# A change to a kernel

A Trainium2 kernel in raw Bass. Each change is traced through the code before it is run; then its result is given, and at the end why.

## The inputs

From the reference program:

~~~python
kernel_name = 'mk_gps_d2_gnn_r16_9e2c30'
~~~

The reference program's inputs, by name, type and shape:

~~~text
x: float32 [3125, 256]
src: int32 [100000]
dst: int32 [100000]
L0_gnn_Wq: float32 [2, 256, 256]
L0_gnn_Wk: float32 [2, 256, 256]
L0_gnn_Wv: float32 [2, 256, 256]
L0_gnn_Wo: float32 [2, 256, 256]
L0_gnn_ln_g: float32 [2, 256]
L0_gnn_ln_b: float32 [2, 256]
L0_gnn_w1: float32 [256, 1024]
L0_gnn_b1: float32 [1024]
L0_gnn_w2: float32 [1024, 256]
L0_gnn_b2: float32 [256]
L0_mix_w_qkv: float32 [768, 256, 5]
L0_mix_bn_gamma: float32 [768]
L0_mix_bn_beta: float32 [768]
L0_mix_w_dw: float32 [768, 1, 5]
L0_mix_w_pw: float32 [768, 32, 1]
L0_mix_w_res: float32 [256, 512, 1]
L0_mix_b_res: float32 [256]
L0_ffn_attention_mask: float32 [8, 1, 1, 256]
L0_ffn_wr: float32 [256, 1]
L0_ffn_br: float32 [1]
L0_ffn_w1: float32 [256, 1024]
L0_ffn_b1: float32 [1024]
L0_ffn_w2: float32 [1024, 256]
L0_ffn_b2: float32 [256]
L1_gnn_W: float32 [256, 256]
L1_mix_Wq: float32 [4, 256, 256]
L1_mix_Wk: float32 [4, 256, 256]
L1_mix_Wv: float32 [4, 256, 256]
L1_mix_Wo: float32 [4, 256, 256]
L1_mix_bo: float32 [4, 256]
L1_mix_ln1_g: float32 [4, 256]
L1_mix_ln1_b: float32 [4, 256]
L1_mix_W1: float32 [4, 256, 1024]
L1_mix_b1: float32 [4, 1024]
L1_mix_W2: float32 [4, 1024, 256]
L1_mix_b2: float32 [4, 256]
L1_mix_ln2_g: float32 [4, 256]
L1_mix_ln2_b: float32 [4, 256]
L1_ffn_W_gat: float32 [256, 16]
L1_ffn_att_src: float32 [4, 4]
L1_ffn_att_dst: float32 [4, 4]
L1_ffn_b_gat: float32 [16]
L1_ffn_ln_gamma: float32 [16]
L1_ffn_ln_beta: float32 [16]
L1_ffn_W1: float32 [4, 256, 512]
L1_ffn_b1: float32 [4, 512]
L1_ffn_W2: float32 [4, 512, 256]
L1_ffn_b2: float32 [4, 256]
L1_ffn_edge_index: int32 [2, 65536]
~~~

## The kernel

This version passes the check below. Parts that the changes do not touch are left out, as marked.

~~~python
from contextlib import ExitStack, contextmanager
import math
import numpy as np
import concourse.bass as bass
from concourse import mybir
F32 = mybir.dt.float32
I32 = mybir.dt.int32
BF16 = mybir.dt.bfloat16
ALU = mybir.AluOpType
ACT = mybir.ActivationFunctionType
AX = mybir.AxisListType.X
N, D, E = 3125, 256, 100000
P = 125
NT = N // P
EP = 128
ET = 784
NV = 816
LIVE = ET + NT - 1
HEADS, DK = 8, 32
ROW = 2 * D
WIDE = HEADS * (DK + 1) + 1
GG = 4
GROUPS = LIVE // GG
NOWHERE = 4095
BIG = 1.0e30
SLOTS = 4
TAIL = 112
EC = 65536 // 128
LOWS, HIGHS, WINDOWS, LAST = 64, 49, 25, 3135
SPLIT = 24
TILES, CHUNKS, PAD = 544, 32, 4095 << 12
# ... lines 32 to 34 left out
TABLE = 46
# ... lines 36 to 72 left out
def hold(eng, sem, value):
    eng.wait_ge(sem, value)
    if not isinstance(value, int):
        eng.sem_inc(HELD[str(eng.engine)], 1)
# ... lines 77 to 79 left out
def before(eng, sem, t, unit=1, more=0, light=False):
    (eng.wait_ge if light else hold_on(eng))(sem, (t + 1) * unit + more)
def this(eng, sem, t, unit=1, more=0, light=False):
# ... lines 83 to 85 left out
class Steps:
    def __init__(self, eng, sem, t=None, per=0):
        self.eng, self.sem, self.t, self.per, self.n = eng, sem, t, per, 0
    def __call__(self, ins):
        self.n += 1
        ins.then_inc(self.sem, 1)
        hold(self.eng, self.sem, self.n if self.t is None else self.t * self.per + self.n)
# ... lines 93 to 96 left out
def setup(nc, ctx):
    g = Names()
    arena = ctx.enter_context(nc.sbuf_tensor("arena", [128, 39104], F32))
# ... lines 100 to 117 left out
    g.pe_steer, g.act_steer, g.wide_steer = steer[0:1, :], steer[32:33, :], steer[64:65, 0:NV]
# ... lines 119 to 134 left out
    g.places = view(38400, E2 // 128).bitcast(I32)
# ... lines 136 to 151 left out
    for e in (nc.sync, nc.scalar, nc.vector, nc.gpsimd, nc.tensor):
        HELD[str(e.engine)] = nc.alloc_semaphore("held_" + str(e.engine).split(".")[-1])
# ... lines 154 to 182 left out
            step = Steps(dve, s["step"])
# ... lines 184 to 196 left out
def plan_visits(nc, g, src, dst, d, x, low, first_weights):
    VC = 8
    VP = NV // VC
# ... lines 200 to 202 left out
    at = [0]
# ... lines 204 to 225 left out
    wn = v(3 * VC, VP)
# ... lines 227 to 240 left out
    with phase(nc, g, "loaded", "iotas", "step", "key_ready", "key_stored", "key_back", "tau_ready", "gathered",
# ... lines 242 to 244 left out
        def _(pool):
# ... lines 246 to 251 left out
            for c in range(VC):
                at = bass.IndirectOffsetOnAxis(taui[:, c:c + 1], 0)
# ... lines 254 to 298 left out
        def _(dve):
            step = Steps(dve, s["step"])
# ... lines 301 to 315 left out
            V.tensor_copy(low.key, low.low_i).then_inc(s["keyed"], 1)
            dve.wait_ge(s["keyed"], 1)
            low.counted(V, s["counted"], 0, 10)
            dve.wait_ge(s["key_back"], 16)
            for c in range(VC):
                step(V.tensor_scalar(junk[:, 0:ET - 1], keyrow[:, 0:ET - 1], vf[:, c:c + 1], 0.0, ALU.is_lt, ALU.add,
                                     accum_out=tau[:, c:c + 1]))
            V.tensor_copy(taui, tau).then_inc(s["tau_ready"], 1)
            step(V.tensor_tensor(w, vf, tau, ALU.subtract))
# ... lines 325 to 331 stand in the diff
            dve.wait_ge(s["tau_ready"], 2)
            step(V.tensor_scalar(steers[:, 0:VC], wi, SLOTS - 1, 9, ALU.bitwise_and, ALU.logical_shift_left))
            step(V.tensor_scalar(steers[:, VC:3 * VC], wni[:, 0:2 * VC], SLOTS - 1, 9, ALU.bitwise_and, ALU.logical_shift_left))
            step(V.tensor_copy(steers[:, 4 * VC:5 * VC], wni[:, 2 * VC:3 * VC]))
            V.tensor_scalar(steers[:, 3 * VC:4 * VC], wi, 8, None, ALU.logical_shift_left).then_inc(s["tau_ready"], 1)
            low.counted(V, s["counted"], 10, SPLIT)
            low.pack(V, step)
            dve.wait_ge(s["gathered"], 32 * VC)
            step(V.tensor_copy(sf, gs))
# ... lines 341 to 374 left out
        def _(pe):
# ... lines 376 to 380 left out
            for c in range(VC):
# ... lines 382 to 384 left out
                bank = g.ps[:, 2 * (c % 2), 0:512]
                nc.tensor.transpose(bank[:, 0:VP], sf[:, a:b], g.ident[0:VP, 0:VP])
                nc.tensor.transpose(bank[:, 256:256 + VP], rel[:, a:b], g.ident[0:VP, 0:VP]).then_inc(s["turned"], 1)
            low.add_up(nc.tensor)
def load_steers(nc, g, d, pool, done):
    nc.gpsimd.dma_start(g.wide_steer, d.steer[4:5, :]).then_inc(done, 16)
    for n, row in enumerate((g.pe_steer, g.act_steer)):
# ... lines 392 to 395 left out
def layernorm(nc, g, x, out, gamma=None, beta=None, side=None, counted=False):
    O3 = None if out is None else out.rearrange("p (t n) -> p t n", t=NT)
    mean, var, rstd, shift = (g.stat[:, k * NT:(k + 1) * NT] for k in range(4))
# ... lines 399 to 401 left out
    half = 0 if gamma is not None else 15
    with phase(nc, g, "step", "counted", "var_ready", "std_ready", "ready", "scaled", "loaded", "side_a", "side_b") as (block, s):
        if side:
            side(block, s)
        if gamma is not None:
# ... lines 407 to 411 left out
        def _(dve):
            step = Steps(dve, s["step"])
# ... lines 414 to 420 left out
            step(V.tensor_tensor(shift, P3[:, :, 1], P3[:, :, 4], ALU.subtract))
            step(V.tensor_scalar(mean, mean, 0.5, None, ALU.mult))
            step(V.tensor_tensor(var, P3[:, :, 2], P3[:, :, 5], ALU.add))
            step(V.tensor_tensor(shift, shift, shift, ALU.mult))
            V.scalar_tensor_tensor(var, shift, D / 4.0, var, ALU.mult, ALU.add).then_inc(s["var_ready"], 1)
            dve.wait_ge(s["std_ready"], 1)
            step(V.reciprocal(rstd, std))
            V.scalar_tensor_tensor(shift, mean, -1.0, rstd, ALU.mult, ALU.mult).then_inc(s["ready"], 1)
            dve.wait_ge(s["ready"], 1)
            if out is None:
                return
            if gamma is not None:
# ... lines 433 to 439 left out
            with dve.Fori(0, half // 5) as i:
                for n in range(5):
                    t = i * 5 + n
                    V.tensor_scalar(col(out, t, D), col(x, t, D), col(rstd, t), col(shift, t), ALU.mult,
                                    ALU.add).then_inc(s["scaled"], 1)
        @block.scalar
        def _(act):
# ... lines 447 to 449 left out
            if out is None:
                return
            with act.Fori(0, (NT - half) // 5) as i:
                for n in range(5):
                    t = i * 5 + (half + n)
                    nc.scalar.activation(col(out, t, D), col(x, t, D), ACT.Identity, bias=col(shift, t),
# ... lines 456 to 462 left out
def tile_pass(nc, g, src, nk, outs, loads, finish, scale=None, shift=None, affine=None, hidden=None, bias=False, tables=None,
              row=None, side=None, weave=None, ready=(), unroll=False, home=None, after_put=None, also=None, stats=None):
    home = home or g
# ... lines 466 to 480 left out
    with phase(nc, g, "loaded", "staged", "turned", "fetched", "up_a", "up_b", "act_a", "act_b", "down",
# ... lines 482 to 485 left out
        def _(sp):
            for dst, dram in loads:
                sp.dma_start(dst, dram, allow_slow_non_contiguous=True).then_inc(s["loaded"], 16)
            if tables:
                n = 16 * len(tables)
                written = (s["written_a"], s["written_b"])
                for q in written:
                    sp.sem_inc(q, n)
                def put(t, u):
# ... lines 495 to 497 left out
                    for dram, rows in tables:
                        sp.dma_start(dram[bass.ds(t * P, P), :], rows[u]).then_inc(written[u], 16)
# ... lines 500 to 511 left out
        def _(act):
            act.sem_inc(s["staged"], 1)
            act.sem_inc(s["act_a"], 1)
            act.sem_inc(s["act_b"], 1)
            if also:
                act.sem_inc(s["taken"], 2)
            def stage(t, u):
                kw = {} if scale is None else {"scale": col(scale, t)}
                if shift is not None:
# ... lines 521 to 553 left out
        def _(pe):
            pe.sem_inc(s["turned"], 1)
            pe.sem_inc(s["up_a"], 1)
            pe.sem_inc(s["up_b"], 1)
            pe.sem_inc(s["down"], 1)
# ... lines 559 to 600 left out
        def _(dve):
            dve.sem_inc(s["fetched"], 1)
            dve.sem_inc(s["stored"], 1)
# ... lines 604 to 631 left out
                split_bias(nc, g, Steps(dve, s["step"])).then_inc(s["bias"], 2)
# ... lines 633 to 637 left out
    V, (hi, rest, mid) = nc.vector, g.bias_parts
# ... lines 639 to 646 left out
def pair_pass(nc, g, src, H, func, finish, ready, scale=None, shift=None, affine=None, side=None, weave=None,
# ... lines 648 to 667 left out
    with phase(nc, g, "staged", "turned", "fetched", "up", "act", "down", "kept", "side_a", "side_b", "step", "bias") as (block, s):
# ... lines 669 to 695 left out
        def _(pe):
            places = Places(weave.sum_pair if weave else None)
# ... lines 698 to 734 left out
        def _(dve):
            places = Places(weave.add_pair if weave else None)
# ... lines 737 to 750 left out
            split_bias(nc, g, Steps(dve, s["step"])).then_inc(s["bias"], 1)
# ... lines 752 to 763 left out
class Scatter:
    BATCH = 8
    def __init__(self, nc, rows, places, values):
        self.nc, self.rows, self.places, self.values = nc, rows.rearrange("(n o) -> n o", o=1), places, values
# ... lines 768 to 773 left out
    def send(self, pool, first, count):
        B = self.BATCH
# ... lines 776 to 793 left out
        self.base, self.places, self.values = EC - TAIL, at[:, 0:TAIL].bitcast(I32), at[:, TAIL:2 * TAIL].bitcast(I32)
# ... lines 795 to 820 left out
class Ranking:
    def __init__(self, nc, g, at, buckets, windows):
# ... lines 823 to 832 left out
        self.count, self.first, self.through = (g.view(at + 128 + 64 * n, 64) for n in range(3))
        self.size, self.size_i, self.end, self.low = (g.view(at + 320 + 32 * n, 32) for n in range(4))
        self.floor = g.view(at + 448, 1)
        self.ran, self.marked, self.added = (nc.alloc_semaphore(f"{n}_{buckets}") for n in ("ran", "marked", "added"))
# ... lines 837 to 841 left out
    def counted(self, V, sem, first=0, last=None):
# ... lines 843 to 902 left out
class RankByLow(Ranking):
# ... lines 904 to 942 left out
    def add_up(self, pe):
        for b in range(LOWS):
            pe.wait_ge(self.marked, b + 1)
            pe.matmul(self.sum, self.g.ident[:, :], self.marks[b % 2], start=(b == 0), stop=(b == LOWS - 1)).then_inc(self.added, 1)
class RankByHigh(Ranking):
    def __init__(self, nc, g, d, scatter):
# ... lines 949 to 951 left out
        self.counts, self.summed, self.steps = (nc.alloc_semaphore(f"high_{n}") for n in ("counts", "summed", "steps"))
# ... lines 953 to 963 left out
                step = Steps(dve, s["step"])
# ... lines 965 to 972 left out
    def add_up(self, V, b):
        V.wait_ge(self.marked, b + 1)
        if b:
            V.wait_ge(self.added, b)
        V.tensor_tensor(self.place, self.place, self.marks[b % 2], ALU.add).then_inc(self.added, 1)
# ... lines 978 to 981 left out
    def add_pair(self, t, place):
        V, q = self.nc.vector, 3 * t + place
# ... lines 984 to 988 left out
        n, places = q - 29, 44
# ... lines 990 to 1037 left out
def mix(nc, g, d, xn, x, w_qkv, gamma, beta, w_dw, w_pw, w_res, b_res, scatter, next_weights):
# ... lines 1039 to 1056 left out
            step = Steps(dve, s["step"])
# ... lines 1058 to 1074 left out
    with phase(nc, g, "staged", "turned", "fetched", "made", "kept", "kept_c") as (block, s):
# ... lines 1076 to 1078 left out
        def _(act):
# ... lines 1080 to 1088 left out
            for i, (t, n) in enumerate(pairs):
# ... lines 1090 to 1092 left out
                nc.scalar.copy(H3[:, 4:6, t * P:(t + n) * P], made[i % 2][2][:, :, 0:n * P]).then_inc(s["kept_c"], 1)
# ... lines 1094 to 1140 left out
    with phase(nc, g, "loaded", "zeroed", "placed", "step", "means", "squares", "rooted", "ready", "done") as (block, s):
        scatter.beside(42)(block, s)
        @block.sync
        def _(sp):
# ... lines 1145 to 1148 left out
            sp.wait_ge(s["zeroed"], 1)
# ... lines 1150 to 1166 left out
        def _(dve):
            V = nc.vector
            step = Steps(dve, s["step"])
            V.memset(g.w1[:, 0:MIX], 0.0).then_inc(s["zeroed"], 1)
# ... lines 1171 to 1186 left out
    with ExitStack() as ctx:
# ... lines 1188 to 1196 left out
        with phase(nc, g, "taken", "turned", "sq1", "nn1", "scaled", "sq3", "nn3", "out_ready",
# ... lines 1198 to 1210 left out
            def _(pe):
                for q in (s["turned"], s["oturned"], s["made"]):
                    pe.sem_inc(q, 1)
# ... lines 1214 to 1242 left out
            def _(act):
                for q in (s["sq1"], s["nn1"], s["sq3"], s["nn3"], s["ofetched"], s["taken"]):
                    act.sem_inc(q, 1)
                def take(t, u):
                    two_before(act, s["turned"], t)
                    nc.scalar.copy(hjT[u], H3[:, :, bass.ds(t * P, P)]).then_inc(s["taken"], 1)
# ... lines 1249 to 1255 left out
                def last(t, u):
                    norm(t, u, 2, "out_ready", num[u], g.o[:, 0:512])
                    this(act, s["oturned"], t)
                    nc.scalar.copy(oT[u], psO[u]).then_inc(s["ofetched"], 1)
# ... lines 1260 to 1272 left out
            def _(dve):
                V = nc.vector
                for q in (s["scaled"], s["out_ready"], s["kept"]):
                    dve.sem_inc(q, 1)
# ... lines 1277 to 1280 left out
                def rescale(t, u):
                    step = Steps(dve, s["step2"], t, 3)
                    this(dve, s["nn1"], t)
                    norm_factor(V, step, nn[u][:, 6:7], nn[u][:, 1:2], ATANH_MAX)
                    step.end()
                    f = nn[u][:, 6:7]
                    c3, q, k, v, _, _ = views(u)
                    raw = psC[u].rearrange("p (g c) -> p g c", g=16)
                    V.tensor_scalar(c3[:, :, 0:64], raw[:, :, 0:64], f, 0.0, ALU.mult, ALU.max)
                    V.tensor_scalar(v, raw[:, :, 64:96], f, None, ALU.mult).then_inc(s["scaled"], 1)
                    this(dve, s["scaled"], t)
# ... lines 1292 to 1308 left out
                def slot(t, u, behind, ahead, ahead2):
                    rescale(t, u)
# ... lines 1311 to 1336 left out
            step = Steps(dve, s["step"])
# ... lines 1338 to 1356 left out
            program(nc.vector, Steps(dve, s["step"]))
def graph_attention_layer(nc, g, d, Wo, gam, bet, upcoming, scatter, first):
# ... lines 1359 to 1383 left out
        step = Steps(V, marks["cut"], t, 3)
# ... lines 1385 to 1390 left out
    def keep_rows(S, t, u):
        S.copy(rows[u][:, 0:D], ps[1][u])
        return S.copy(rows[u][:, D:ROW], ps[2][u])
# ... lines 1394 to 1396 left out
    S3 = g.sums.rearrange("p (t c) -> p t c", c=WIDE)
    S4 = S3[:, :, 0:WIDE - 1].rearrange("p t (h c) -> p t h c", c=DK + 1)
    z = g.ht[0:P, 0:NT * HEADS].rearrange("p (t h) -> p t h", h=HEADS)
    with phase(nc, g, "step", "counted", "rooted") as (block, s):
# ... lines 1401 to 1413 left out
        def _(dve):
            V = nc.vector
            step = Steps(dve, s["step"])
            if first:
                step(V.tensor_scalar(g.coef[:, 0:NT], S3[:, :, WIDE - 1], 0.0, None, ALU.is_gt))
                V.tensor_scalar(g.coef[:, NT:2 * NT], S3[:, :, WIDE - 1], 1.0, None, ALU.max).then_inc(s["counted"], 1)
# ... lines 1420 to 1433 left out
    add = add_into(down, g.h, g.unit)
# ... lines 1435 to 1439 left out
        at = scatter.take(count)
# ... lines 1441 to 1450 left out
def edge_attention(nc, g, d):
    RG, LAG, VB = 10, 6, 16
    NB = NV // VB
    SG = VB // GG
# ... lines 1455 to 1459 left out
    ms = [g.view(37610, GG * WIDE).rearrange("p (j c) -> p j c", c=WIDE),
          g.h1[:, 0:GG * WIDE].rearrange("p (j c) -> p j c", c=WIDE)]
# ... lines 1462 to 1479 left out
    zeros = cat[0:P, 1328:1464].bitcast(BF16)
    def heads(m):
        return m[:, :, 0:WIDE - 1].rearrange("p j (h c) -> p j h c", c=DK + 1)
    flat = g.ps.rearrange("p b n -> p (b n)")
    psQ = flat[:, 2048:2048 + GG * D]
    psF = g.ps[0:P, 7, 500:508]
    psX = g.ps[:, 7, 0:EP]
    psC = g.ps[0:HEADS, 7, 128:160]
    psS = g.ps[:, 7, 160:196]
# ... lines 1489 to 1495 stand in the diff
        linked = [s[f"linked{c}"] for c in range(2)]
        @block.gpsimd
        def _(pool):
            for k in range(GROUPS):
                if k >= RG:
                    pool.wait_ge(s["weighed"], k - RG + 1)
                for j in range(GG):
                    v = k * GG + j
                    nc.gpsimd.indirect_dma_start(ring[k % RG][:, j, :], None, d.kv,
                                                 bass.IndirectOffsetOnAxis(g.srcv[:, v:v + 1], 0)).then_inc(got[k % RG], 16)
        @block.sync
        def _(sp):
            for b in range(NB):
                if b >= 4:
                    sp.wait_ge(s["picked"], SG * (b - 3))
                    sp.wait_ge(s["carried"], b - 3)
                sp.dma_start(ohT[b % 4], d.rel[b * VB * EP:(b + 1) * VB * EP].partition_broadcast(P)).then_inc(rel[b % 4], 16)
                if b >= 2:
                    sp.wait_ge(s["shifted"], b - 1)
                sp.dma_start(link[b % 2], d.link[b * VB:(b + 1) * VB, :].unsqueeze(1)
                             .to_broadcast([VB, HEADS, EP + 1])).then_inc(linked[b % 2], 16)
                for n in range(2):
                    sp.dma_start(conn[b % 2][:, n * VB:(n + 1) * VB],
                                 d.conn[n, b * VB:(b + 1) * VB].partition_broadcast(HEADS)).then_inc(linked[b % 2], 16)
        @block.vector
        def _(dve):
            V = nc.vector
            chain = Steps(dve, s["chain"])
            V.memset(zeros, 0.0)
            V.memset(spread, 0.0)
            V.memset(ms[0][:, :, WIDE - 1:WIDE], 1.0)
            V.memset(ms[1][:, :, WIDE - 1:WIDE], 1.0).then_inc(s["set"], 1)
            dve.wait_ge(s["set"], 1)
            chain(V.memset(spread[:, 0:1], -BIG))
            chain(V.memset(spread[:, 33:34], -BIG))
# ... lines 1531 to 1545 stand in the diff
                    dve.wait_ge(s["turned"], b - 1)
                dve.wait_ge(s["multiplied"], k + 1)
                V.tensor_reduce(score[b % 2][:, at:at + GG * HEADS], pr.rearrange("p (m c) -> p m c", c=DK), AX,
                                ALU.add).then_inc(s["reduced"], 1)
            def hot(k):
                if k >= 2:
                    dve.wait_ge(s["summed"], 1 + GG * (k - 1))
                wide = [EP, GG, P]
                V.tensor_tensor(oh[k % 2].rearrange("p (j n) -> p j n", j=GG), g.iota[:, 0:P].unsqueeze(1).to_broadcast(wide),
                                g.relv[:, k * GG:(k + 1) * GG].unsqueeze(2).to_broadcast(wide), ALU.is_equal).then_inc(s["hot"], 1)
            def weigh(k):
                b, at = k // SG, (k % SG) * GG * HEADS
                dve.wait_ge(s["weights"], b + 1)
                if k >= 2:
                    dve.wait_ge(s["summed"], 1 + GG * (k - 1))
                a = weight[:, at:at + GG * HEADS].rearrange("p (j h) -> p j h", j=GG)
                V.tensor_tensor(heads(ms[k % 2])[:, :, :, 0:DK],
                                ring[k % RG][:, :, D:ROW].rearrange("p j (h c) -> p j h c", c=DK),
                                a.unsqueeze(3).to_broadcast([EP, GG, HEADS, DK]), ALU.mult).then_inc(s["weighed"], 1)
            def local_ends(b):
# ... lines 1566 to 1570 left out
                V.tensor_tensor(ends, local[:, EP - 1:EP + 1].unsqueeze(2).to_broadcast([128, 2, VB]),
                                g.own_visit.unsqueeze(1).to_broadcast([128, 2, VB]), ALU.mult).then_inc(s["ended"], 1)
            def carry(b):
                L, C = link[b % 2], conn[b % 2]
                V.tensor_scalar(first_row, ohT[b % 4][:, 0:1], SCALE, None, ALU.mult)
                dve.wait_ge(s["crossed"], b + 1)
                if b:
                    chain(V.tensor_copy(spread[:, 0:1], spread[:, VB:VB + 1]))
                V.tensor_tensor_scan(spread[:, 1:VB + 1], C[:, 0:VB], psC[:, 0:VB], spread[:, 0:1], ALU.add, ALU.max)
                chain(V.tensor_tensor_scan(spread[:, 17:33][:, ::-1], C[:, VB:2 * VB][:, ::-1], psC[:, VB:2 * VB][:, ::-1], -BIG,
                                           ALU.add, ALU.max))
                chain(V.tensor_scalar(best, spread[:, 17:18], L[0:HEADS, 0:1], spread[:, 0:1], ALU.add, ALU.max))
                chain(V.tensor_tensor(drop, spread[:, 0:1], best, ALU.subtract))
                V.tensor_scalar(drops, g.ident[0:HEADS, 0:HEADS], drop, None, ALU.mult).then_inc(s["carried"], 1)
            def shift(b):
                L = link[b % 2]
                dve.wait_ge(s["selected"], b + 1)
                chain(V.tensor_tensor(picked_ends, psS.rearrange("p (n j) -> p n j", n=2)[:, :, 0:VB],
                                      g.own_visit.unsqueeze(1).to_broadcast([128, 2, VB]), ALU.mult))
                chain(V.tensor_reduce(init, picked_ends, AX, ALU.add))
                chain(V.tensor_tensor_scan(fwd, L[:, 0:EP], xT, init[:, 0:1], ALU.add, ALU.max))
                chain(V.tensor_tensor_scan(top[:, ::-1], L[:, 1:EP + 1][:, ::-1], fwd[:, ::-1], init[:, 1:2], ALU.add, ALU.max))
                V.tensor_tensor(low, xT, top, ALU.subtract).then_inc(s["shifted"], 1)
            def rescale(b):
                _, at = nc.values_load_multi_w_load_instructions(
                    g.pe_steer[:, b * VB * 2:b * VB * 2 + 1], engines=[nc.vector.engine], min_val=0, max_val=(SLOTS - 1) * 512,
# ... lines 1597 to 1628 stand in the diff
            for n in range(SLOTS):
                ins = nc.tensor.matmul(g.ps[0:P, n, 0:WIDE], zeros[0:1, 0:P], zeros[0:1, 0:WIDE], start=True, stop=True)
            ins.then_inc(s["summed"], 1)
            def pick(k):
                b = k // SG
                _, at = nc.values_load_multi_w_load_instructions(
                    g.act_steer[:, k * 2 * GG + GG:(k + 1) * 2 * GG], engines=[nc.tensor.engine], min_val=0, max_val=(NT - 1) * D,
                    skip_runtime_bounds_check_because="a window clamped below NT, times 256")
                pe.wait_ge(s["one_hot"], b + 1)
                if k:
                    pe.wait_ge(s["multiplied"], k)
                for j in range(GG):
                    e = ((k % SG) * GG + j) * EP
                    for m, q in enumerate(g.q_pieces):
                        ins = nc.tensor.matmul(psQ[:, j * D:(j + 1) * D], ohT[b % 4][:, e:e + EP], q[:, bass.ds(at[j], D)],
                                               start=(m == 0), stop=(m == 2))
                ins.then_inc(s["picked"], 1)
            def turn(b):
                pe.wait_ge(s["reduced"], min(GROUPS, SG * (b + 1)))
                if b:
                    pe.wait_ge(s["factors"], b)
                nc.tensor.transpose(psX, score[b % 2], g.ident[:, :]).then_inc(s["turned"], 1)
            def cross(b):
                pe.wait_ge(s["ended"], b + 1)
                nc.tensor.matmul(psC, g.own_head, ends.rearrange("p n j -> p (n j)"), start=True, stop=True).then_inc(s["crossed"], 1)
            def select(b):
                pe.wait_ge(s["carried"], b + 1)
                nc.tensor.matmul(psS, g.head_own, spread, start=True, stop=True).then_inc(s["selected"], 1)
            def turn_back(b):
                pe.wait_ge(s["shifted"], b + 1)
                nc.tensor.transpose(psA, low, g.ident[:, :]).then_inc(s["turned_back"], 1)
            def factor_row(b):
                pe.wait_ge(s["carried"], b + 1)
                pe.wait_ge(s["shifted"], b + 1)
                nc.tensor.matmul(psF, g.ones[0:HEADS, 0:P], drops, start=True, stop=True).then_inc(s["f_made"], 1)
# ... lines 1664 to 1699 stand in the diff
                    act.wait_ge(s["shifted"], b)
                nc.scalar.copy(xT, psX).then_inc(s["x_kept"], 1)
            def factors(b):
                act.wait_ge(s["f_made"], b + 1)
                act.wait_ge(s["turned_back"], b + 1)
                if b:
                    act.wait_ge(s["rescaled"], b)
                nc.scalar.activation(factor, psF, ACT.Exp, scale=first_row).then_inc(s["factors"], 1)
            def weights(b):
                act.wait_ge(s["turned_back"], b + 1)
                if b:
                    act.wait_ge(s["weighed"], SG * b)
                nc.scalar.activation(weight, psA, ACT.Exp, scale=SCALE).then_inc(s["weights"], 1)
# ... lines 1713 to 1733 stand in the diff
                act.wait_ge(s["weights_z"], b + 1)
                if k >= 2:
# ... lines 1736 to 1754 stand in the diff
def routed_ffn(nc, g, a, d, scatter):
    xn, x = g.h, g.x
    layernorm(nc, g, x, xn, side=together(scatter.beside(12), fetching(
        (g.mlp_w, big_weights(g, a["L0_ffn_w1"], a["L0_ffn_w2"])), (g.small_b, small_weights(g, a["L0_ffn_b1"], a["L0_ffn_b2"])))))
    K1 = max(1, int(0.5 * N))
    K1 = K1 - 1 if K1 > 1 else 1
    wr = g.h1[0:P, 0:D]
    br = g.vec[0:P, 40:41]
    at = [19200]
# ... lines 1764 to 1772 left out
    marks, through, zeros, tri = take(2 * NT), take(NT), take(NT), take(P)
    products, X3 = (b.rearrange("p (t n) -> p t n", t=NT) for b in (g.b2, xn))
    with phase(nc, g, "loaded", "step", "tri", "counted", "summed", "marked", "placed") as (block, s):
# ... lines 1776 to 1794 left out
        def _(dve):
            V = nc.vector
            step = Steps(dve, s["step"])
# ... lines 1798 to 1802 left out
            V.memset(zeros, 0.0)
# ... lines 1804 to 1835 left out
            step(V.tensor_tensor_scan(through, above, zeros, 0.0, ALU.add, ALU.max))
# ... lines 1837 to 1854 left out
def table_pass(nc, g, d, scatter):
# ... lines 1856 to 1859 left out
    R = 4
# ... lines 1861 to 1863 left out
    places = TABLE
    first = scatter.take(places)
    cut = lambda t: [pieces[t % R][:, n * D:(n + 1) * D] for n in range(3)]
    with phase(nc, g, "staged", "turned", "fetched", "made", "high", "rest", "mid", "low", "x_out", *[f"written{n}" for n in range(R)]) as (block, s):
        written = [s[f"written{n}"] for n in range(R)]
        @block.gpsimd
        def _(pool):
            nc.gpsimd.dma_start(d.x_kept, g.x).then_inc(s["x_out"], 16)
            scatter.send_along(pool, first, places, s["made"], range(0, NT))
# ... lines 1873 to 1881 left out
        def _(act):
# ... lines 1883 to 1886 left out
            def middle(t):
                act.wait_ge(s["rest"], t + 1)
                nc.scalar.copy(cut(t)[1], rest[t % 2]).then_inc(s["mid"], 1)
# ... lines 1890 to 1947 left out
class Convolution:
    RG = 3
    def __init__(self, nc, g, d, scatter):
# ... lines 1951 to 1955 left out
        self.bank = [g.ps[0:P, 6 + n, :] for n in range(2)]
        self.got = [nc.alloc_semaphore(f"conv_got{n}") for n in range(self.RG)]
        self.hot, self.summed, self.added, self.back = (nc.alloc_semaphore(f"conv_{n}") for n in ("hot", "summed", "added", "back"))
# ... lines 1959 to 1965 left out
    def one_hots(self, k):
        g, wide = self.g, [EP, GG, P]
        self.nc.vector.tensor_tensor(self.oh[k % 2].rearrange("p (j n) -> p j n", j=GG),
                                     g.iota[:, 0:P].unsqueeze(1).to_broadcast(wide),
                                     g.relv[:, k * GG:(k + 1) * GG].unsqueeze(2).to_broadcast(wide), ALU.is_equal).then_inc(self.hot, 1)
    def beside(self, pairs, places=0, last=False, behind=0):
# ... lines 1972 to 1979 left out
        def side(block, s):
# ... lines 1981 to 1983 left out
            def _(pool):
# ... lines 1985 to 1987 left out
                for v in range(first * GG, end * GG):
# ... lines 1989 to 1991 left out
                    nc.gpsimd.indirect_dma_start(self.rows[v % (self.RG * GG)], None, self.d.pieces,
                                                 bass.IndirectOffsetOnAxis(g.srcv[:, v:v + 1], 0)).then_inc(self.got[k % self.RG], 16)
# ... lines 1994 to 2001 left out
    def finish(self, y):
        nc, g = self.nc, self.g
        old = g.b2
        with phase(nc, g, "step") as (block, s):
# ... lines 2006 to 2009 left out
            def _(dve):
                V = nc.vector
                step = Steps(dve, s["step"])
                A3 = self.acc.rearrange("p (t n) -> p t n", t=NT)
                dve.wait_ge(self.added, LIVE)
# ... lines 2015 to 2018 left out
        nc.clear_and_free_semaphores(self.got + [self.hot, self.summed, self.added, self.back])
        nc.all_engine_barrier()
class Woven:
# ... lines 2022 to 2024 left out
        self.home = None
# ... lines 2026 to 2029 left out
    def sum_pair(self, t, place):
# ... lines 2031 to 2036 left out
        pe.wait_ge(c.hot, k + 1)
# ... lines 2038 to 2047 left out
    def add_pair(self, t, place):
# ... lines 2049 to 2054 left out
        _, home = nc.values_load_multi_w_load_instructions(
            g.act_steer[:, k * 2 * GG + GG + 2 * (q % 2):k * 2 * GG + GG + 2 * (q % 2) + 2], engines=[dve.engine], min_val=0,
            max_val=(NT - 1) * D, skip_runtime_bounds_check_because="a window clamped below NT, times 256")
        dve.wait_ge(c.summed, q + 1)
        for j in range(2):
# ... lines 2060 to 2062 left out
            dve.tensor_tensor(at, at, c.bank[q % 2][:, j * D:(j + 1) * D], ALU.add).then_inc(c.added, 1)
        if q % 2 and k + 2 < GROUPS:
            c.one_hots(k + 2)
def linear_attention(nc, g, a, d, l, conv):
# ... lines 2067 to 2095 left out
    S = float(DK) ** -0.25
# ... lines 2097 to 2107 left out
    with phase(nc, g, "kcol", "kturn", "kmax", "krow", "ksub", "kexp", "qsub", "qexp", "zeroed", "masked", "step", "made", "ready",
               "fused") as (block, s):
        conv.beside(0, places=SOFT)(block, s)
        @block.tensor
        def _(pe):
# ... lines 2113 to 2116 left out
            pe.wait_ge(s["zeroed"], 1)
# ... lines 2118 to 2143 left out
        def _(dve):
            V = nc.vector
            step = Steps(dve, s["step"])
            V.tensor_tensor(kcol, kcol, k_row(NT - 1), ALU.max).then_inc(s["kcol"], 1)
            V.memset(g.o[0:1, 256:384], 0.0).then_inc(s["zeroed"], 1)
            V.memset(hd, 0.0).then_inc(s["masked"], 1)
# ... lines 2150 to 2154 left out
            dve.wait_ge(s["masked"], 1)
            for b in range(4):
                V.memset(hd[32 * b:32 * b + 32, 32 * b:32 * b + 32], 1.0).then_inc(s["masked"], 1)
# ... lines 2158 to 2176 left out
            dve.wait_ge(s["masked"], 5)
# ... lines 2178 to 2213 left out
class SortedEdges:
# ... lines 2215 to 2225 left out
    def prepare(self):
        nc, g, d, CS, LONG = self.nc, self.g, self.d, self.CS, self.STEPS_
        NB = 5
        at = [25760]
# ... lines 2230 to 2243 left out
        flat = g.ps.rearrange("p b n -> p (b n)")
# ... lines 2245 to 2247 left out
        with phase(nc, g, "blank", "blocks", "seq", "step", "cast", "steers", "turn", "linked", "ended", "turned", "stored",
# ... lines 2249 to 2273 left out
            def _(dve):
                V = nc.vector
                step = Steps(dve, s["step"])
# ... lines 2277 to 2294 left out
                V.tensor_copy(steers[:, NB:2 * NB], seven).then_inc(s["steers"], 1)
# ... lines 2296 to 2322 left out
class Lookup:
    B = 16
    NB = TILES // B
    LAG = 3
    def __init__(self, nc, g, d, edges, ad):
# ... lines 2328 to 2330 left out
        self.bank = [g.ps[:, 6 + n, 0:self.B * HEADS4] for n in range(2)]
# ... lines 2332 to 2334 left out
        self.hot, self.looked, self.kept, self.blank = (nc.alloc_semaphore(f"look_{n}") for n in ("hot", "looked", "kept", "blank"))
        self.share = TILES // EX4
        self.place = {"PE": 0, "DVE": 0}
    def feed(self, eng):
        b = self.fed
        self.fed += 1
        if b >= 2:
            eng.wait_ge(self.hot, b - 1)
# ... lines 2343 to 2354 left out
    def beside(self, e, stores):
        def side(block, s):
            @block.gpsimd
            def _(pool):
# ... lines 2359 to 2362 left out
                for n, t in enumerate(mine):
# ... lines 2364 to 2367 left out
                    nc.gpsimd.indirect_dma_start(self.edges.rows[:, t, 0:20], None, self.d.tab,
                                                 bass.IndirectOffsetOnAxis(self.edges.src[:, t:t + 1], 0)).then_inc(self.got[e], 16)
# ... lines 2370 to 2379 left out
    def compare(self, V, b):
# ... lines 2381 to 2383 left out
        V.tensor_scalar(self.oh[b % 2], self.raw[b % 2], self.g.lane[:, :], None, ALU.is_equal).then_inc(self.hot, 1)
    def keep(self, V, b):
        V.wait_ge(self.looked, b + 1)
        V.tensor_copy(self.edges.rows[:, b * self.B:(b + 1) * self.B, 20:24],
                      self.bank[b % 2].rearrange("p (t h) -> p t h", h=HEADS4)).then_inc(self.kept, 1)
    def add_pair(self, t, place):
        V, q = self.nc.vector, self.place["DVE"]
# ... lines 2391 to 2400 left out
    def sum_pair(self, t, place):
# ... lines 2402 to 2407 left out
        if first % self.B == 0:
            pe.wait_ge(self.hot, b + 1)
            if b >= 2:
                pe.wait_ge(self.kept, b - 1)
        _, at = nc.values_load_multi_w_load_instructions(
            self.edges.at_look[:, first:first + 2], engines=[pe.engine], min_val=0, max_val=(WINDOWS - 1) * HEADS4,
            skip_runtime_bounds_check_because="a window clamped below WINDOWS, times 4")
# ... lines 2415 to 2421 left out
    def close(self):
        self.nc.clear_and_free_semaphores(self.got + self.came + [self.hot, self.looked, self.kept, self.blank])
        self.nc.all_engine_barrier()
def edge_weights(nc, g, look):
# ... lines 2426 to 2428 left out
    flat = g.ps.rearrange("p b n -> p (b n)")
# ... lines 2430 to 2436 left out
    with phase(nc, g, "ordered", "turned", "step", "put", "rowed", "carried", "turned_back") as (block, s):
        @block.vector
        def _(dve):
            V = nc.vector
            step = Steps(dve, s["step"])
# ... lines 2442 to 2446 left out
            for n in range(2):
# ... lines 2448 to 2462 left out
                if n == 0:
                    V.tensor_copy(rows[:, 384 + HEADS4:512], rows[:, 256:384 - HEADS4]).then_inc(s["carried"], 1)
                else:
                    V.tensor_copy(rows[:, 384:512 - HEADS4], rows[:, 256 + HEADS4:384]).then_inc(s["carried"], 1)
                dve.wait_ge(s["turned_back"], n + 1)
# ... lines 2468 to 2470 left out
        def _(pe):
# ... lines 2472 to 2475 left out
            for n in range(2):
# ... lines 2477 to 2479 left out
                pe.wait_ge(s["carried"], n + 1)
                nc.tensor.matmul(psC, rows[0:1, 384:512], g.ones[0:1, 0:1], start=True, stop=True).then_inc(s["turned_back"], 1)
    top = fwd.rearrange("p (c k h) -> p c k h", c=CHUNKS, h=HEADS4)
    A = natural(across)
    with phase(nc, g, "turned", "step", "shifted", "expd") as (block, s):
# ... lines 2485 to 2490 left out
        def _(dve):
            V = nc.vector
            step = Steps(dve, s["step"])
# ... lines 2494 to 2505 left out
            V.tensor_tensor(t3, z, t3, ALU.subtract).then_inc(s["shifted"], 1)
# ... lines 2507 to 2513 left out
        def _(act):
            act.wait_ge(s["shifted"], 1)
            nc.scalar.activation(E.rows[:, :, 16:20], fwd.rearrange("p (t h) -> p t h", h=HEADS4), ACT.Exp).then_inc(s["expd"], 1)
            act.wait_ge(s["expd"], 1)
def edge_totals(nc, g, d, E, total, x_back, third, back):
# ... lines 2519 to 2523 left out
    flat = g.ps.rearrange("p b n -> p (b n)")
    all_ = g.view(21600, WINDOWS * 24)
    mine = g.view(22300, NT * 24, P).rearrange("p (t c) -> p t c", c=24)
    with phase(nc, g, "set", "begun", "high", "rest", "mid", "low", "hot", "summed", "final", "step", "reduced", "stored",
# ... lines 2528 to 2558 left out
        def _(pe):
# ... lines 2560 to 2562 left out
            for k in range(NC):
                pe.wait_ge(s["hot"], k + 1)
                pe.wait_ge(s["low"], k + 1)
                for j in range(CH):
                    t = k * CH + j
                    if j % 4 == 0:
                        _, at = nc.values_load_multi_w_load_instructions(
                            E.at_sum[:, t:t + 4], engines=[pe.engine], min_val=0, max_val=(WINDOWS - 1) * 72 + 24,
                            skip_runtime_bounds_check_because="a window's place of 72 words, seven to a bank")
# ... lines 2572 to 2599 left out
            step = Steps(dve, s["step"])
# ... lines 2601 to 2608 left out
            V.tensor_tensor(own, own, top, ALU.subtract).then_inc(s["shifted"], 1)
# ... lines 2610 to 2626 left out
def experts(nc, g, a, d, out):
# ... lines 2628 to 2677 left out
            step = Steps(dve, s["step"])
# ... lines 2679 to 2708 left out
    back = nc.alloc_semaphore("rows_back")
    sums = edge_totals(nc, g, d, edges, node, total, third, back)
    at = [19200]
# ... lines 2712 to 2738 left out
            step = Steps(dve, s["step"])
# ... lines 2740 to 2776 left out
            V.tensor_tensor(sc3, sc3, m1.unsqueeze(2).to_broadcast([P, NT, EX]), ALU.subtract).then_inc(s["shifted"], 1)
# ... lines 2778 to 2875 left out
~~~

## The check

Each version is built for the chip and then run in the instruction-level simulator with its race detector on. The run must end, and the outputs must be finite and agree with the reference within bounds. A version can fail by a data race, a semaphore race, a deadlock, NaN or inf, wrong values, a read of memory that it has not written, or a refusal by the build. The simulator fills memory that was never written with NaN and refuses most reads of bytes that still belong to an earlier tile. The race detector takes semaphore waits and drains, with what follows from them, as order. Queue order serves between TensorE's matmuls and transposes, except in the row-tile case below; on another engine it does not order a compute instruction's write after an earlier compute instruction's read, whatever the distance. It also counts as data races, when nothing orders them, two engines on one PSUM bank and 32-partition quadrant, reads included; two matmuls from different row tiles of one tiling mode into one bank and quadrant; and two Pool instructions in which different Q7 cores both read or both write the same 16 partitions, the cores being counted from each operand's start partition. A wait on an engine's compute instruction covers its earlier compute instructions. Most reads of SBUF or PSUM bytes last written under another tensor's name are refused, padding included.

## Change 1, to the kernel above

~~~diff
--- before.py
+++ after.py
@@ -325,7 +325,7 @@
             step(V.tensor_scalar(wbase, w, float(P), None, ALU.mult))
             step(V.tensor_scalar(w, w, float(NT - 1), None, ALU.min))
             V.tensor_copy(wi, w).then_inc(s["tau_ready"], 1)
-            step(V.tensor_scalar(wn[:, 0:VC], w, 2.0, None, ALU.add))
+            step(V.tensor_scalar(wn[:, 0:VC], w, 1.0, None, ALU.add))
             step(V.tensor_scalar(wn[:, VC:2 * VC], w, 3.0, None, ALU.add))
             step(V.tensor_scalar(wn[:, 2 * VC:3 * VC], w, float(WIDE), None, ALU.mult))
             step(V.tensor_copy(wni, wn))
@@ -1489,7 +1489,7 @@
     psA = g.ps[:, 7, 196:324]
     eq = [f"got{c}" for c in range(RG)] + [f"rel{c}" for c in range(4)] + [f"linked{c}" for c in range(2)]
     with phase(nc, g, "set", "chain", "one_hot", "picked", "multiplied", "reduced", "turned", "x_kept", "ended", "crossed",
-               "carried", "selected", "shifted", "turned_back", "weights", "factors", "rescaled", "weighed", "f_made", "hot", "z_kept", "zeroed",
+               "carried", "selected", "shifted", "turned_back", "weights", "factors", "rescaled", "weighed", "f_made", "hot", "z_kept",
                "summed", "evicted", "last", "weights_z", *eq) as (block, s):
         got = [s[f"got{c}"] for c in range(RG)]
         rel = [s[f"rel{c}"] for c in range(4)]
@@ -1531,15 +1531,13 @@
             def one_hot(b):
                 dve.wait_ge(rel[b % 4], 16 * (b // 4 + 1))
                 V.tensor_scalar(ohT[b % 4], ohT[b % 4], g.lane[0:P, :], None, ALU.is_equal).then_inc(s["one_hot"], 1)
-            def multiply(k, between=None):
+            def multiply(k):
                 dve.wait_ge(got[k % RG], 16 * GG * (k // RG + 1))
                 if k:
                     dve.wait_ge(s["reduced"], k)
                 dve.wait_ge(s["picked"], k + 1)
                 V.tensor_tensor(pr.rearrange("p (j c) -> p j c", j=GG), ring[k % RG][:, :, 0:D],
                                 psQ.rearrange("p (j c) -> p j c", j=GG), ALU.mult).then_inc(s["multiplied"], 1)
-                if between is not None:
-                    rescale(between)
             def reduce(k):
                 b, at = k // SG, (k % SG) * GG * HEADS
                 if b >= 2:
@@ -1597,32 +1595,33 @@
                     skip_runtime_bounds_check_because="a bank number masked to SLOTS, times 512")
                 dve.wait_ge(s["factors"], b + 1)
                 dve.wait_ge(s["summed"], 1 + b * VB)
-                if b:
-                    dve.wait_ge(s["zeroed"], b * VB)
                 bank = flat[0:P, bass.ds(at[0], WIDE - 1)].rearrange("p (h c) -> p h c", c=DK + 1)
                 V.tensor_tensor(bank, bank, factor.unsqueeze(2).to_broadcast([P, HEADS, DK + 1]), ALU.mult).then_inc(s["rescaled"], 1)
             one_hot(0)
             one_hot(1)
             for k in range(GROUPS + LAG - 1):
                 b, n = k // SG, k % SG
-                ripe = b - 1 if n == 2 and 1 <= b <= NB else None
+                chained = 1 <= b <= NB
                 if k < GROUPS:
-                    multiply(k, ripe)
-                elif ripe is not None:
-                    rescale(ripe)
-                if n == 0 and 1 <= b <= NB:
+                    multiply(k)
+                if n == 0 and chained:
                     local_ends(b - 1)
+                if k == LAG - 1:
+                    hot(0)
+                if k >= LAG - 1:
+                    weigh(k - LAG + 1)
+                if n == 1 and chained:
+                    rescale(b - 1)
+                if n == 0 and chained:
+                    carry(b - 1)
+                if LAG - 1 <= k < GROUPS + LAG - 2:
+                    hot(k - LAG + 2)
                 if k < GROUPS:
                     reduce(k)
-                if n == 0 and 1 <= b <= NB:
-                    carry(b - 1)
-                if n == 1 and b >= 1 and b + 1 < NB:
+                if n == 0 and chained:
+                    shift(b - 1)
+                if n == 2 and b >= 1 and b + 1 < NB:
                     one_hot(b + 1)
-                if k >= LAG - 1:
-                    hot(k - LAG + 1)
-                    weigh(k - LAG + 1)
-                if n == 0 and 1 <= b <= NB:
-                    shift(b - 1)
         @block.tensor
         def _(pe):
             pe.wait_ge(s["set"], 1)
@@ -1664,36 +1663,36 @@
             def add_up(k):
                 b = k // SG
                 _, at = nc.values_load_multi_w_load_instructions(
-                    g.pe_steer[:, k * 2 * GG:k * 2 * GG + GG], engines=[nc.tensor.engine], min_val=0, max_val=(SLOTS - 1) * 512,
+                    g.pe_steer[:, k * 2 * GG:(k + 1) * 2 * GG], engines=[nc.tensor.engine], min_val=0, max_val=(SLOTS - 1) * 512,
                     skip_runtime_bounds_check_because="a bank number masked to SLOTS, times 512")
                 pe.wait_ge(s["weighed"], k + 1)
                 pe.wait_ge(s["z_kept"], k + 1)
                 pe.wait_ge(s["hot"], k + 1)
                 pe.wait_ge(s["rescaled"], b + 1)
                 for j in range(GG):
-                    if k * GG + j >= 2:
-                        pe.wait_ge(s["zeroed"], k * GG + j - 1)
+                    v = k * GG + j
+                    if v >= 2:
+                        pe.wait_ge(s["evicted"], v - 1)
+                    nc.tensor.matmul(flat[0:P, bass.ds(at[GG + j], 1)], zeros[0:1, 0:P], zeros[0:1, 0:1], start=True, stop=True)
                     nc.tensor.matmul(flat[0:P, bass.ds(at[j], WIDE)], oh[k % 2][:, j * P:(j + 1) * P], ms[k % 2][:, j, :], start=False,
                                      stop=True, skip_group_check=True).then_inc(s["summed"], 1)
             for k in range(GROUPS + LAG):
                 b, n = k // SG, k % SG
-                chained = 1 <= b <= NB
+                chained, crossing = n == 0 and 1 <= b <= NB, n == 1 and 1 <= b <= NB
                 if k < GROUPS:
                     pick(k)
-                if n == 0 and chained:
+                if crossing:
+                    cross(b - 1)
+                if k >= LAG:
+                    add_up(k - LAG)
+                if chained:
                     turn(b - 1)
-                if n == 0 and chained:
-                    cross(b - 1)
-                if n == 1 and chained:
+                if crossing:
+                    select(b - 1)
                     factor_row(b - 1)
                     turn_back(b - 1)
-                if k >= LAG:
-                    add_up(k - LAG)
-                if n == 0 and chained:
-                    select(b - 1)
         @block.scalar
         def _(act):
-            act.sem_inc(s["evicted"], 2)
             def keep_x(b):
                 act.wait_ge(s["turned"], b + 1)
                 if b:
@@ -1713,21 +1712,20 @@
                 if b >= 2:
                     act.wait_ge(s["z_kept"], SG * (b - 1))
                 nc.scalar.activation(weight_z[b % 2], psA, ACT.Exp, scale=SCALE).then_inc(s["weights_z"], 1)
-            def evict(k):
+            def places(k):
                 _, bank = nc.values_load_multi_w_load_instructions(
                     g.act_steer[:, k * 2 * GG:k * 2 * GG + GG], engines=[nc.scalar.engine], min_val=0, max_val=(SLOTS - 1) * 512,
                     skip_runtime_bounds_check_because="a bank number masked to SLOTS, times 512")
                 _, home = nc.values_load_multi_w_load_instructions(
                     g.wide_steer[:, k * GG:(k + 1) * GG], engines=[nc.scalar.engine], min_val=0, max_val=(NT - 1) * WIDE,
                     skip_runtime_bounds_check_because="a window clamped below NT, times 265")
-                _, clean = nc.values_load_multi_w_load_instructions(
-                    g.pe_steer[:, k * 2 * GG + GG:(k + 1) * 2 * GG], engines=[nc.scalar.engine], min_val=0, max_val=(SLOTS - 1) * 512,
-                    skip_runtime_bounds_check_because="a bank number masked to SLOTS, times 512")
+                return bank, home
+            def evict(k, bank, home):
                 for j in range(GG):
                     v = k * GG + j
-                    act.wait_ge(s["evicted"], v + 2)
                     act.wait_ge(s["summed"], v + 1)
-                    nc.scalar.copy(flat[0:P, bass.ds(clean[j], WIDE)], zeros[:, 0:WIDE]).then_inc(s["zeroed"], 1)
+                    if v:
+                        act.wait_ge(s["evicted"], v)
                     nc.scalar.copy(g.sums_all[:, bass.ds(home[j], WIDE)], flat[0:P, bass.ds(bank[j], WIDE)]).then_inc(s["evicted"], 1)
             def keep_z(k):
                 b, at = k // SG, (k % SG) * GG * HEADS
@@ -1736,19 +1734,21 @@
                     act.wait_ge(s["summed"], 1 + GG * (k - 1))
                 a = weight_z[b % 2][:, at:at + GG * HEADS].rearrange("p (j h) -> p j h", j=GG)
                 nc.scalar.copy(heads(ms[k % 2])[:, :, :, DK], a).then_inc(s["z_kept"], 1)
+            where = places(0)
             for k in range(GROUPS + LAG):
                 b, n = k // SG, k % SG
-                chained = 1 <= b <= NB
-                if n == 0 and chained:
-                    keep_x(b - 1)
-                if n == 1 and chained:
+                if k >= LAG:
+                    evict(k - LAG, *where)
+                if n == 1 and 1 <= b <= NB:
                     weights(b - 1)
                     factors(b - 1)
-                if k >= LAG:
-                    evict(k - LAG)
                 if LAG - 1 <= k < GROUPS + LAG - 1:
                     keep_z(k - LAG + 1)
-            act.wait_ge(s["evicted"], LIVE + 2)
+                if n == 0 and 1 <= b <= NB:
+                    keep_x(b - 1)
+                if LAG <= k < GROUPS + LAG - 1:
+                    where = places(k - LAG + 1)
+            act.wait_ge(s["evicted"], LIVE)
             act.wait_ge(s["summed"], LIVE + 1)
             nc.scalar.copy(g.sums_all[:, NT * WIDE:(NT + 1) * WIDE], g.ps[0:P, (NT - 1) % SLOTS, 0:WIDE]).then_inc(s["last"], 1)
             act.wait_ge(s["last"], 1)
~~~

### Trace

1. The diff, hunk by hunk.
 - `wn[:, 0:VC]` becomes w+1 instead of w+2. After `bitwise_and` with 3 and shift 9 it feeds the second GG words per group of `g.pe_steer`.
 - The semaphore `zeroed` goes.
 - `multiply` loses `between`.
 - DVE loop: `rescale` moves to n==1, `one_hot` to n==2, `hot` runs one group ahead, and `carry`, `reduce` and `weigh` change order.
 - PE `add_up`: eight steer words, a wait on `evicted`, a one-column zero matmul with `start=True`. PE loop: `cross` moves to n==1, with `select` after `add_up`.
 - ACT: no zero copy, no initial `sem_inc(evicted, 2)`, `places` loaded early, loop reordered, final wait LIVE.

2. Which banks do the steers name? `steers[:, 0:VC]` is w&3. The `VC:3*VC` columns hold (w+1)&3 and (w+3)&3. `act_steer` gives `evict` a bank and `wide_steer` gives w*WIDE. The final copy places bank (NT-1)%4 in slot NT, so slot w takes window w-1, consistent with (w+3)&3. Thus visit v adds in bank w, clears w+1, and its eviction reads w-1.

3. Does the clear replace the zeros? The Trainium skill's PSUM page says `first_mm` clears the bits of the whole bank in each written quadrant, and a later matmul without it overwrites where a bit is clear. P=125 touches all four quadrants. The zero matmul sets column 0 to 0 with its bit set; the other 264 columns stay clear. The next window's first add overwrites these and adds to 0 in column 0. Window 0 starts from the initial zero matmul, where bits are set and data is 0. Repeated clears while w stays the same hit only w+1. The numbers come out right.

4. Can a clear hit a bank not yet evicted? At visit u bank w_u+1 held window w_u-3. Its last needed eviction is at a visit with w_v=w_u-2, so v≤u-2 for its first, final-valued copy. Re-copies while w_v=w_u-2 also have v≤u-2, provided windows step by at most one, as a merge of 784 tiles and 25 windows in 808 visits does. The PE waits `evicted >= u-1`, covering evictions 0..u-2. That covers all of them.

5. PE against ACT in one bank? With eviction v outstanding the PE can be at v or v+1. It touches w_v to w_v+2; ACT reads w_v+3 modulo 4. First trips: visits 0 and 1 have no wait, reach at most bank 2, and eviction 0 reads bank 3. At visit 2 `evicted >= 1` precedes any clear of bank 3. Disjoint throughout, and eviction v waits for `summed >= v+1`, the initial increment plus visits 0..v-1.

6. DVE `rescale(b)` against ACT, without `zeroed`. It waits `summed >= 1+16b`. Visit 16b-1 waited for `evicted >= 16b-2`, so outstanding evictions are 16b-2, 16b-1 and 16b, reading banks W-3 to W-1 for W=w_16b. None equals W. Earlier readers of bank W have w_v=W-3, hence v≤16b-3, all covered. Later readers need visit 16b, which needs `rescaled >= b+1`. If W is fresh, stale finite data is scaled and then overwritten; column 0 stays 0. The PE adds nothing meanwhile.

7. Bank 7 carries psX, psC, psS, psA and psF. PE `turn(b)` waits `factors >= b`, after ACT read psA and psF. `keep_x` reads psX; `cross(b)` waits `ended`. The wait inside `local_ends` is left out, but its text is unchanged. DVE reads psC before incrementing `carried`; `select` waits for that. DVE reads psS before `shifted`; `factor_row` and `turn_back` wait for that. ACT starts `weights` only after `turned_back`, following both matmuls. No two engines overlap there.

8. Deadlock, k=4 and 5. PE: pick(4), turn(0) with `reduced >= 4`. ACT keep_x(0). DVE multiply(4), local_ends(0), then carry(0) waits `crossed >= 1`. PE pick(5) needs `multiplied >= 5`, already there, then cross(0), then select(0) after carry. DVE reduce(4), shift(0). PE factor_row(0), turn_back(0). ACT weights(0), factors(0), keep_z(0). DVE multiply(5), hot(0), weigh(0), rescale(0), hot(1) proceed.

9. k=8 and 9. PE add_up(2) needs weighed 3, hot 3 and z_kept 3, from iterations 7, 6 and 7. Its visit 11 needs evictions through 9, in ACT's evict(2), which leads iteration 8. Then turn(1), keep_z(3), keep_x(1), local_ends(1), weigh(3), carry(1). PE pick(9), cross(1), then add_up(3) needs weigh(3), placed before carry, hot(3) from iteration 7, keep_z(3). hot(4) needs `summed >= 13`, add_up(2). select(1), shift(1), turn_back(1), weights(1) with `weighed >= 4`, factors(1), weigh(4), rescale(1) with `summed >= 17`, then add_up(4). No cycle.

10. Last trips. one_hot(50) comes at k=198 before pick(200). hot(201) is at k=205, weigh(201) at 206. turn(50) at 204 needs `reduced >= 202`; rescale(50) at 205; add_up(200) at 206; add_up(201) at 207. ACT loads places(201) at 206 and evicts at 207. `evicted` ends at 808=LIVE.

11. Reused buffers under the new order. `oh` and `ms` wait for `summed >= 1+4(k-1)`, groups through k-2. `weight` waits for weigh(4b-1). `first_row` in carry(b) follows factors(b-1) through turn(b), keep_x(b) and `x_kept`, the last in left-out lines, and also through rescale(b-1). `drops` and `spread` follow cross(b), queued after factor_row(b-1) and select(b-1). `pr` keeps its `reduced` wait. Sync's `carried` and `shifted` waits are met earlier than their consumers.

12. Operands. `zeros` is bf16, written before `set`, and [1,125] by [1,1] into an fp32 column is legal. Its row start is 0, as for the full-height matmuls, so it is no different row position. Eight PE steer words replace four; the builder's capacity is not printed, though ACT held twelve before.

13. The riskiest access is the PE clear of bank w+1 beside ACT evictions. `pe.wait_ge(s["evicted"], v - 1)` with the w-1 bank closes it. Remaining doubt lies in left-out lines and register limits. The forecast is a pass.

Verdict before the run: it passes the check (chance of passing: 85 in 100).

### Result

The version passed the check. It also gave the right result on a Trainium2 chip.

## Why change 1 passed

A near version failed with a data race:

~~~text
RaceCondition: Single-core race (core 0)
WRITE(arena) without proper synchronization with prior op WRITE(arena) which is Activation instruction #380, but this WRITE is only synchronized with Activation instructions through #379.
Prior Instruction I-44783 : ACT TensorCopy out=[dt.float32@arena_set:R[Activation_tmp_44792][[39104, 125], [1, 265]]] in=[dt.float32@ps_set:R[Activation_tmp_44786][[4096, 125], [1, 265]]]  update:S[evicted_10]++1
Current Instruction I-44795 : ACT TensorCopy out=[dt.float32@arena_set:R[Activation_tmp_44804][[39104, 125], [1, 265]]] in=[dt.float32@ps_set:R[Activation_tmp_44798][[4096, 125], [1, 265]]]  update:S[evicted_10]++1
~~~

From that version to this one:

~~~diff
--- before.py
+++ after.py
@@ -1725,4 +1725,6 @@
                     v = k * GG + j
                     act.wait_ge(s["summed"], v + 1)
+                    if v:
+                        act.wait_ge(s["evicted"], v)
                     nc.scalar.copy(g.sums_all[:, bass.ds(home[j], WIDE)], flat[0:P, bass.ds(bank[j], WIDE)]).then_inc(s["evicted"], 1)
             def keep_z(k):
~~~

The easiest break is in `evict`. Consecutive visits in one window have the same `home[j]`, so ACT writes the same 265 columns of `g.sums_all` again. The old `act.wait_ge(s["evicted"], v + 2)`, with `act.sem_inc(s["evicted"], 2)`, ordered each copy after all earlier ones. This change drops both and writes `if v:` / `act.wait_ge(s["evicted"], v)`, which does the same for a count starting at 0.

The near version lacks those two lines. Its link through `evicted` is indirect: `summed >= v + 1` covers PE visit v-1, whose `evicted` wait covers copies 0 to v-3. By that link copies v-2 and v-1 stay unordered with copy v. The message reports two ACT copies of [1, 265] into `arena`, both incrementing `evicted_10`, the later one ordered only through #379 and not #380. It names no visit; the earlier is likely v-2 or v-1.

The deciding rule comes from the message: without a wait, the detector does not take ACT's queue order as order between two writes. The Trainium skill calls ACT's queue strict FIFO; that is issue order. The near version on a chip: not run.

PSUM holds as well: the clear of bank w+1 waits for `evicted >= v - 1`, while outstanding evictions read other banks.

The trace in hindsight. The forecast was right. Steps 4 to 6 decided the PSUM side: the clear at visit u follows evictions 0 to u-2, and the PE and DVE touch other banks than the outstanding copies. Steps 8 to 10 closed the order of waits; 808 evictions recount correctly. The gap is the ACT write after write on `g.sums_all`: step 5 cites only the `summed` wait, and no step tests `act.wait_ge(s["evicted"], v)`, the line the near version shows to be needed. Step 13 ranked the bank clear as riskiest. Steps 7 and 11 leaned partly on left-out lines, and step 12 on a builder limit that is not printed. The passing build settles the doubt in step 12 over eight PE steer words, and the run settles the step order for the simulator; the chip gave the right result too.

To carry over. When a change rewrites the waits around copies whose destination offset comes from a register and can repeat, check that each copy still waits for the previous copy on the same engine, since a chain through another engine may cover only older ones.
